# A change to a kernel

A Trainium2 kernel in raw Bass. Each change is traced through the code before it is run; then its result is given, and at the end why.

## The inputs

From the reference program:

~~~python
kernel_name = 'mk_decoder_preln_d1_seqx_r4_4a2bb2'
~~~

The reference program's inputs, by name, type and shape:

~~~text
x: float32 [16, 256, 256]
ctx_1024: float32 [16, 77, 256]
L0_attn_w_cq: float32 [256, 96]
L0_attn_g_qnorm: float32 [96]
L0_attn_w_dq_nope: float32 [96, 512]
L0_attn_w_dq_rope: float32 [96, 1024]
L0_attn_w_ckv: float32 [256, 32]
L0_attn_g_kvnorm: float32 [32]
L0_attn_w_dk_nope: float32 [32, 512]
L0_attn_w_dv: float32 [32, 512]
L0_attn_w_krope: float32 [256, 64]
L0_attn_w_imp: float32 [256, 1]
L0_attn_w_selk: float32 [256, 1536]
L0_attn_w_selv: float32 [256, 512]
L0_attn_w_wink: float32 [256, 1536]
L0_attn_w_winv: float32 [256, 512]
L0_attn_w_gate: float32 [256, 3]
L0_attn_w_proj: float32 [512, 256]
L0_xattn_Wq: float32 [256, 256]
L0_xattn_bq: float32 [256]
L0_xattn_Wk: float32 [256, 256]
L0_xattn_bk: float32 [256]
L0_xattn_Wv: float32 [256, 256]
L0_xattn_bv: float32 [256]
L0_xattn_Wo: float32 [256, 256]
L0_xattn_bo: float32 [256]
L0_ffn_w_gate: float32 [768, 256]
L0_ffn_w_up: float32 [768, 256]
L0_ffn_w_down: float32 [256, 768]
~~~

## The kernel

This version passes the check below. Parts that the changes do not touch are left out, as marked.

~~~python
from contextlib import ExitStack
import numpy as np
import concourse.bass as bass
from concourse import mybir
ALU = mybir.AluOpType
ACT = mybir.ActivationFunctionType
AX = mybir.AxisListType
F32 = mybir.dt.float32
BF16 = mybir.dt.bfloat16
P = 128
B, T, C = 16, 256, 256
TT, CT = T // P, C // P
HEADS, GROUP = 16, 4
GROUPS = HEADS // GROUP
PART = 32
# ... lines 16 to 18 left out
KEEP = 64
QL, KVL = 96, 32
LC = QL + KVL + 3
CTX = 77
XD = C // HEADS
XH = P // XD
INNER = 768
IT = INNER // P
# ... lines 27 to 43 left out
    def __init__(self, sem, per, first=0):
        self.sem, self.per, self.first = sem, per, first
    def wait(self, eng, b, k):
        assert k + self.first > 0
        eng.wait_ge(self.sem, b * self.per + k + self.first)
    def wait_all(self, eng, passes):
        eng.wait_ge(self.sem, passes * self.per + self.first)
def build(nc, io):
    with ExitStack() as outer:
        x1_dram = nc.dram_tensor("x1_scratch", (B, P, TT * C), F32, kind="Internal").ap()
        h_dram = nc.dram_tensor("h_scratch", (B, P, CT * T), F32, kind="Internal").ap()
        x2_dram = nc.dram_tensor("x2_scratch", (B, P, TT * C), F32, kind="Internal").ap()
# ... lines 56 to 61 left out
def self_attention(nc, io, x1_dram, ident, hmax):
    with ExitStack() as ctx:
# ... lines 64 to 67 left out
        def prime(eng, *signals):
            for s in signals:
                eng.sem_inc(s.sem, s.first)
# ... lines 71 to 80 left out
        w_proj = sb("w_proj", [P, GROUPS, C])
# ... lines 82 to 86 left out
        before = sb("before", [P, TT, T])
# ... lines 88 to 91 left out
        xin = sb("xin", [P, TT, C])
        xres = sb("x_residual", [P, TT, C])
# ... lines 94 to 97 left out
        xn = sb("xn", [P, TT, C])
# ... lines 99 to 131 left out
        x1 = sb("x1", [P, TT, C])
        ps = ctx.enter_context(nc.psum_tensor("ps", [P, 8, 512], F32))
# ... lines 134 to 152 left out
        s_xnT_ps = signal("xnT_ps", 1)
# ... lines 154 to 196 left out
        ahead = {
            4: ([], ["stats"]),
            6: ([], ["norm"]),
# ... lines 200 to 255 left out
        def _(sp):
            prime(sp, *s_group, s_out)
# ... lines 258 to 294 left out
        def _(pe):
            prime(pe, s_selT_ps)
            pe.wait_ge(s_w.sem, 16 * len(loads))
            pe.wait_ge(s_init.sem, 5)
            def normed_transposes(b):
# ... lines 300 to 303 left out
                m.then_inc(s_xnT_ps.sem, 1)
# ... lines 305 to 448 left out
            def projection(b):
                s_o.wait(pe, b, GROUPS)
                for i in range(TT):
                    for g in range(GROUPS):
                        m = pe.matmul(bO[:, i * C:(i + 1) * C], OT[:, g, i * P:(i + 1) * P], w_proj[:, g, :],
# ... lines 454 to 472 left out
        def _(act):
# ... lines 474 to 487 left out
            def take(todo):
                for b, step in todo:
                    if step == "xnT":
                        s_xnT_ps.wait(act, b, 1)
# ... lines 492 to 505 left out
                    elif step in ("value0", "value1", "value2", "value3", "value4"):
                        k = int(step[5:])
                        s_v_ps.wait(act, b, k + 1)
                        rows = KEEP if k == 4 else P
                        copy(V[0:rows, k, :], bM[0:rows, :], s_v)
# ... lines 511 to 546 left out
        def _(pool):
            prime(pool, s_rot)
# ... lines 549 to 555 left out
            def inverse_root(b, k, out, src, n, ready, done):
                ready.wait(pool, b, k)
                pool.tensor_tensor(out, src, minus_half[:, 0:n], ALU.pow).then_inc(done.sem, 1)
            def rotate(b, k, out, width):
                s_mul.wait(pool, b, k + 1)
                pool.tensor_tensor(out, rot1[:, :, 0:width], rot2[:, :, 0:width], ALU.add)\
                    .then_inc(s_rot.sem, 1)
            def take(todo):
                for b, step in todo:
                    if step == "stats":
                        inverse_root(b, 1, rstd[:, :], vareps[:, :], TT, s_ve, s_rstd)
                    elif step == "ms":
                        inverse_root(b, 4, rlat[:, :, :].rearrange("p a b -> p (a b)"),
# ... lines 569 to 580 left out
            def scale(b, h):
                s_coef.wait(pool, b, h + 1)
                pool.tensor_tensor(held[:, 1 + h % 2:2 + h % 2], minus_half[:, 0:1], minus_half[:, 1:2], ALU.add)
# ... lines 584 to 601 left out
        def _(dve):
            prime(dve, s_x1, s_xn)
# ... lines 604 to 607 left out
            def statistics(b):
# ... lines 609 to 616 left out
                dve.tensor_scalar(vareps[:, :], meanvar[:, :, 1], LN_EPS, None, ALU.add).then_inc(s_ve.sem, 1)
            def norm(b):
# ... lines 619 to 623 left out
            def mean_squares(b):
                s_lat.wait(dve, b, 1)
                s_rot.wait(dve, b, 0)
                for k, (i, n, a, z) in enumerate(latent_parts):
                    if k:
                        s_ms.wait(dve, b, k)
                    dve.tensor_tensor_reduce(sq[:, 0, 0:z - a], lat[:, i, a:z], lat[:, i, a:z],
                                             1.0 / (z - a), RMS_EPS, ALU.mult, ALU.add,
# ... lines 632 to 637 left out
            def own_importance(b):
                s_srow.wait(dve, b, 1)
                for i in range(TT):
                    dve.tensor_tensor_reduce(junk[:, i, 0:P], srow[:, i * P:(i + 1) * P], ident[:, :], 1.0,
                                             0.0, ALU.mult, ALU.add, scol[:, i:i + 1]).then_inc(s_rankop.sem, 1)
            def ties(b):
# ... lines 644 to 647 left out
                for i in range(TT):
                    s_rankop.wait(dve, b, 3 + i)
                    dve.tensor_tensor_reduce(junk[:, i, :], junk[:, i, :], before[:, i, :], 1.0, 0.0,
                                             ALU.mult, ALU.add, tie[:, i:i + 1]).then_inc(s_rankop.sem, 1)
            def larger(b):
# ... lines 653 to 656 left out
                for i in range(TT):
                    s_rankop.wait(dve, b, 7 + i)
                    dve.tensor_reduce(cnt[:, i:i + 1], junk[:, i, :], AX.X, ALU.add)\
                        .then_inc(s_rankop.sem, 1)
                for i in range(TT):
                    s_rankop.wait(dve, b, 9 + i)
                    dve.tensor_scalar(chosen[:, i:i + 1], cnt[:, i:i + 1], tie[:, i:i + 1], KEEP - 0.5,
                                      ALU.add, ALU.is_lt).then_inc(s_chosen.sem, 1)
# ... lines 665 to 690 left out
            takes = {"stats": statistics, "norm": norm, "ms": mean_squares, "nlat": normed_latents,
# ... lines 692 to 708 left out
                            .then_inc(s_gate.sem, 1)
                    elif step == "krope":
                        s_kr_ps.wait(dve, b, 1)
                        products(b, 0, halves, rope_k, T, scale=1.0 / HEADS)
                    elif isinstance(step, tuple) and step[1] != 1:
                        group_products(b, *step)
            def maxima(b, h):
                S = head_scores(h)
                s_s.wait(dve, b, h + 1)
                if h >= 2:
                    s_exp.wait(dve, b, 6 * (h - 1))
                m = nmax[:, h % 2, :]
                both = lambda at, n, apart: S[:, at:at + 2 * apart].rearrange("p (a k) -> p a k", k=apart)[:, :, 0:n]
                dve.tensor_reduce(m[:, 0:2], both(S1, T, T + KEEP), AX.X, ALU.max, negate=True)\
                    .then_inc(s_max.sem, 1)
                dve.tensor_reduce(m[:, 3:5], both(S0, P, P + KEEP), AX.X, ALU.max, negate=True)\
                    .then_inc(s_max.sem, 1)
                sel = S[:, S1 + T:S0 + P + KEEP].rearrange("p (a k) -> p a k", k=KEEP)
                dve.tensor_reduce(m[:, 2:6:3], sel[:, 0:8:7, :], AX.X, ALU.max, negate=True)\
                    .then_inc(s_max.sem, 1)
            def coefficients(b, h):
                s_exp.wait(dve, b, 6 * (h + 1))
                if h >= 2:
                    s_pn.wait(dve, b, 6 * (h - 1))
                if h == 0:
                    s_gate.wait(dve, b, 2)
                dve.reciprocal(rinv[:, h % 2, :], rsum[:, h % 2, :]).then_inc(s_rinv.sem, 1)
                s_rinv.wait(dve, b, h + 1)
                dve.tensor_tensor(coef[:, h % 2, :].rearrange("p (a k) -> p a k", a=2),
                                  rinv[:, h % 2, :].rearrange("p (a k) -> p a k", a=2),
                                  gate[:, :].unsqueeze(1).to_broadcast([P, 2, 3]), ALU.mult)\
                    .then_inc(s_coef.sem, 1)
            def evacuate(b, h):
                s_pt_ps.wait(dve, b, h + 1)
                dve.tensor_copy(PT[:, h % GROUP, 0:2 * T], b4).then_inc(s_pta.sem, 1)
            def row(b, nxt):
                for h in range(SLOTS):
                    take(steps(b, h, 0, nxt))
                    if h < HEADS:
                        maxima(b, h)
                    take(steps(b, h, 1, nxt))
                    if 1 <= h <= HEADS:
                        coefficients(b, h - 1)
                    if LAG <= h < HEADS + LAG:
                        evacuate(b, h - LAG)
                s_proj.wait(dve, b, 1)
                s_xres.wait(dve, b, 16)
                s_out.wait(dve, b, 0)
                dve.tensor_tensor(x1[:, :, :].rearrange("p a b -> p (a b)"), bO,
                                  xres[:, :, :].rearrange("p a b -> p (a b)"), ALU.add).then_inc(s_x1.sem, 1)
            take([(0, s) for s in first_row])
            with dve.Fori(0, B - 1) as b:
                row(b, True)
            row(B - 1, False)
def cross_attention(nc, io, x1_dram, h_dram, x2_dram, ident, hmax):
    with ExitStack() as ctx:
        def sb(name, shape, dt=F32):
            return ctx.enter_context(nc.sbuf_tensor(name, shape, dt))
        def two(name, shape):
            return [sb(name + "_%d" % r, shape) for r in range(2)]
        def signals(name, per=1, first=0):
            return [Signal(ctx.enter_context(nc.semaphore("s_%s_%d" % (name, r))), per, first)
                    for r in range(2)]
        def prime(eng, *pairs):
            for pair in pairs:
                for s in pair:
                    eng.sem_inc(s.sem, s.first)
        w_x = sb("w_x", [P, 4, CT, C])
        own16 = sb("own16", [P, XH])
        xb = sb("xb", [P, 2, CT])
        xrow = sb("xrow", [P, 2, C])
        minus_half = sb("minus_half2", [P, TT])
        x1 = two("x1", [P, TT, C])
        x1b = two("x1b", [P, TT, C])
        ctxT = two("ctxT", [P, CT, CTX])
        stats = two("stats2", [P, 2, TT, 6])
        meanvar = two("meanvar2", [P, 2, TT, 2])
        vareps = two("vareps2", [P, 2, TT])
        rstd = two("rstd2", [P, 2, TT])
        held = two("held2", [P, 1])
# ... lines 789 to 794 stand in the diff
        nmax2 = two("nmax2", [P, HEADS])
        P2 = two("P2", [P, TT, HEADS, CTX])
        rs2 = two("rs2", [P, TT, HEADS])
        ri2 = two("ri2", [P, TT, HEADS])
        PT2 = two("PT2", [P, HEADS, T])
        O2T = two("O2T", [P, CT, T])
        x2 = two("x2", [P, TT, C])
        hT = two("hT", [P, CT, T])
        hm = two("hm", [P, 1])
        ps = ctx.enter_context(nc.psum_tensor("ps_x", [P, 8, 512], F32))
        bank = lambda r, n: ps[:, 4 * r + n, :]
        loads = [(w_x, "w_x"), (own16, "own16"), (xb, "xb"), (xrow, "xrow")]
        s_w = ctx.enter_context(nc.semaphore("s_x_weights"))
        s_init = ctx.enter_context(nc.semaphore("s_x_init"))
        s_in = signals("x1_loaded", 32)
        s_ln = [signals("x_ln_ops_1", 5), signals("x_ln_ops_2", 5)]
# ... lines 811 to 819 stand in the diff
        s_q2 = signals("xq", 1)
        s_s2 = signals("xscores", 2)
        s_sub2 = signals("xshifted", 4)
        s_e2 = signals("xexp", 2)
        s_r2 = signals("xsum", 4)
# ... lines 825 to 831 stand in the diff
        s_hm = signals("h_max", 1)
        s_hmax = Signal(ctx.enter_context(nc.semaphore("s_h_running_max")), 2, first=1)
        s_out = signals("x_stored", 32, first=1)
        PAIRS = B // 2
        STAGES = 10
        def rows(eng, early, first, second):
            def period(old, new, nxt):
                for k in range(STAGES):
                    for row, stages in ((old, second), (new, first), (nxt, early)):
                        if row:
                            for step in stages.get(k, []):
                                step(*row)
            period(None, None, (0, 0))
            period(None, (0, 0), (0, 1))
            with eng.Fori(0, PAIRS - 1) as b:
                period((b, 0), (b, 1), (b + 1, 0))
                period((b, 1), (b + 1, 0), (b + 1, 1))
            period((PAIRS - 1, 0), (PAIRS - 1, 1), None)
            period((PAIRS - 1, 1), None, None)
        def tile(step, i):
            return lambda b, r: step(b, r, i)
        block = ctx.enter_context(nc.Block())
        @block.sync
        def _(sp):
            prime(sp, s_out)
            for tile, name in loads:
                dims = len(tile.shape)
                dst = tile[:, :] if dims == 2 else tile[:, :, :] if dims == 3 else tile[:, :, :, :]
                sp.dma_start(dst, io[name]).then_inc(s_w, 16)
            def load(b, r):
                s_x1b[r].wait(sp, b, 0)
                sp.dma_start(x1[r][:, :, :].rearrange("p a b -> p (a b)"),
                             x1_dram[bass.ds(2 * b + r, 1)].rearrange("o p c -> p (o c)"))\
                    .then_inc(s_in[r].sem, 16)
                s_kv_ps[r].wait(sp, b, 0)
                sp.dma_start(ctxT[r][:, :, :], io["ctxT"][bass.ds(2 * b + r, 1)].rearrange(
                    "o (i p) c -> p (o i) c", p=P)).then_inc(s_in[r].sem, 16)
            def store(b, r):
                s_x2[r].wait(sp, b, 1)
                sp.dma_start(x2_dram[bass.ds(2 * b + r, 1)].rearrange("o p c -> p (o c)"),
                             x2[r][:, :, :].rearrange("p a b -> p (a b)")).then_inc(s_out[r].sem, 16)
                s_xnT[1][r].wait(sp, b, 1)
                sp.dma_start(h_dram[bass.ds(2 * b + r, 1)].rearrange("o p c -> p (o c)"),
                             hT[r][:, :, :].rearrange("p a b -> p (a b)")).then_inc(s_out[r].sem, 16)
            for r in range(2):
                load(0, r)
            with sp.Fori(0, PAIRS - 1) as b:
                for r in range(2):
                    load(b + 1, r)
                    store(b, r)
            for r in range(2):
                store(PAIRS - 1, r)
            for r in range(2):
# ... lines 885 to 904 stand in the diff
                    s_o2[r].wait(pe, b, 0)
                for i in range(TT):
                    for c in range(CT):
                        m = pe.transpose(bank(r, 2)[:, c * T + i * P:c * T + (i + 1) * P],
                                         xn[r][:, k, i, c * P:(c + 1) * P], ident[:, :])
                m.then_inc(s_xnT_ps[k][r].sem, 1)
            def queries(b, r):
                s_xnT[0][r].wait(pe, b, 1)
                s_x2[r].wait(pe, b, 0)
                for f in range(CT):
                    for c in range(CT):
                        m = pe.matmul(bank(r, 3)[:, f * T:(f + 1) * T], w_x[:, 0, c, f * P:(f + 1) * P],
                                      xnT[r][:, c, :], start=(c == 0), stop=(c == CT - 1))
                m.then_inc(s_q2_ps[r].sem, 1)
            def scores(b, r, i):
                if i:
                    s_sub2[r].wait(pe, b, 2 * i)
# ... lines 922 to 928 stand in the diff
                        m = pe.matmul(bank(r, 2 * f + n)[:, 0:4 * CTX], q2[r][:, f, i * P:(i + 1) * P],
                                      Kbd[r][:, f, 4 * n:4 * n + 4, :].rearrange("p a b -> p (a b)"),
                                      start=True, stop=True)
                m.then_inc(s_s2[r].sem, 1)
            def probs_transposes(b, r, i):
                s_n2[r].wait(pe, b, i + 1)
                s_sub2[r].wait(pe, b, 4)
                for n in range(4):
                    k = 4 * i + n
                    if k >= 2:
                        s_t2[r].wait(pe, b, k - 1)
                    for m4 in range(4):
                        m = pe.transpose(bank(r, n % 2)[0:CTX, m4 * P:(m4 + 1) * P],
                                         P2[r][:, i, 4 * n + m4, :], ident[:, :])
# ... lines 943 to 948 stand in the diff
                        m = pe.matmul(bank(r, 2)[32 * j:32 * (j + 1), f * T:(f + 1) * T],
                                      Vz[r][:, pair, w, :, :].rearrange("p a b -> p (a b)"),
                                      PT2[r][0:CTX, 2 * pair + w, :], start=(w == 0 and f == 0), stop=(w == 1),
                                      skip_group_check=True)
                m.then_inc(s_o2_ps[r].sem, 1)
            def output(b, r):
                s_o2[r].wait(pe, b, 1)
                for i in range(TT):
                    for f in range(CT):
# ... lines 958 to 964 stand in the diff
        @block.scalar
        def _(act):
            prime(act, s_t2, s_o2, s_xnT[1])
            def copy(out, src, sig):
                act.activation(out, src, ACT.Copy).then_inc(sig.sem, 1)
            def normed(b, r, k):
                s_xnT_ps[k][r].wait(act, b, 1)
                if k:
                    s_out[r].wait(act, b, 0)
                copy((hT if k else xnT)[r][:, :, :].rearrange("p a b -> p (a b)"), bank(r, 2), s_xnT[k][r])
            def exps(b, r, i):
                s_sub2[r].wait(act, b, 2 * i + 2)
                p = P2[r][:, i, :, :].rearrange("p h k -> p (h k)")
                act.activation(p, p, ACT.Exp).then_inc(s_e2[r].sem, 1)
            def evacuate(b, r, i):
                for n in range(4):
                    s_t2_ps[r].wait(act, b, 4 * i + n + 1)
                    copy(PT2[r][0:CTX, 4 * n:4 * n + 4, i * P:(i + 1) * P],
                         bank(r, n % 2)[0:CTX, :].rearrange("p (h t) -> p h t", h=4), s_t2[r])
            def heads_out(b, r):
                s_o2_ps[r].wait(act, b, 1)
                copy(O2T[r][:, :, :].rearrange("p a b -> p (a b)"), bank(r, 2), s_o2[r])
            rows(act, {7: [tile(normed, 0)]},
                 {3: [tile(exps, 0)], 5: [tile(exps, 1)]},
                 {3: [tile(evacuate, 0)], 5: [tile(evacuate, 1)], 6: [heads_out], 9: [tile(normed, 1)]})
        @block.gpsimd
        def _(pool):
            prime(pool, s_x1b)
            for r in range(2):
                pool.memset(Vz[r][:, :, :, :, :], 0.0).then_inc(s_init, 1)
            pool.memset(minus_half[:, :], -0.5).then_inc(s_init, 1)
            pool.wait_ge(s_w, 16 * len(loads))
            pool.wait_ge(s_init, 3)
            def inverse_root(b, r, k):
                s_ln[k][r].wait(pool, b, 5)
                pool.tensor_tensor(rstd[r][:, k, :], vareps[r][:, k, :], minus_half[:, :], ALU.pow)\
                    .then_inc(s_rstd[k][r].sem, 1)
            def biased(b, r):
                s_in[r].wait(pool, b, 32)
                s_x2[r].wait(pool, b, 0)
                s_xn[0][r].wait(pool, b, 2)
                pool.tensor_tensor(x1b[r][:, :, :], x1[r][:, :, :],
                                   xrow[:, 1:2, :].to_broadcast([P, TT, C]), ALU.add)\
                    .then_inc(s_x1b[r].sem, 1)
            def blocks(b, r):
                s_kv[r].wait(pool, b, 1)
                for f in range(CT):
# ... lines 1012 to 1025 stand in the diff
            dve.sem_inc(s_hmax.sem, s_hmax.first)
            dve.wait_ge(s_w, 16 * len(loads))
            dve.wait_ge(s_init, 3)
            def statistics(b, r, k):
                src = (x2 if k else x1)[r]
                (s_x2 if k else s_in)[r].wait(dve, b, 1 if k else 32)
                for i in range(TT):
                    dve.bn_stats(stats[r][:, k, i, :], src[:, i, :]).then_inc(s_ln[k][r].sem, 1)
                s_ln[k][r].wait(dve, b, 2)
                dve.tensor_copy(held[r][:, 0:1], stats[r][:, k, 0, 0:1])
                for i in range(TT):
                    dve.bn_aggr(meanvar[r][:, k, i, :], stats[r][:, k, i, :]).then_inc(s_ln[k][r].sem, 1)
                s_ln[k][r].wait(dve, b, 4)
                dve.tensor_scalar(vareps[r][:, k, :], meanvar[r][:, k, :, 1], LN_EPS, None, ALU.add)\
                    .then_inc(s_ln[k][r].sem, 1)
            def norm(b, r, k):
                src = (x2 if k else x1)[r]
                s_rstd[k][r].wait(dve, b, 1)
                s_xnT_ps[k][r].wait(dve, b, 0)
                for i in range(TT):
                    dve.tensor_scalar(xn[r][:, k, i, :], src[:, i, :], meanvar[r][:, k, i, 0:1], rstd[r][:, k, i:i + 1],
                                      ALU.subtract, ALU.mult).then_inc(s_xn[k][r].sem, 1)
# ... lines 1048 to 1063 stand in the diff
                    m = dve.tensor_scalar(q2[r][:, f, :], bank(r, 3)[:, f * T:(f + 1) * T], xb[:, 0, f:f + 1],
                                          XD ** -0.5, ALU.add, ALU.mult)
                m.then_inc(s_q2[r].sem, 1)
            def shift(b, r, i):
                s_s2[r].wait(dve, b, i + 1)
                S = ps[:, 4 * r:4 * r + 4, 0:4 * CTX].rearrange("p f (h k) -> p f h k", k=CTX)
                dve.tensor_reduce(nmax2[r][:, :].rearrange("p (f h) -> p f h", f=4), S, AX.X, ALU.max,
                                  negate=True).then_inc(s_sub2[r].sem, 1)
                s_sub2[r].wait(dve, b, 2 * i + 1)
                dve.tensor_tensor(P2[r][:, i, :, :].rearrange("p (f h) k -> p f h k", f=4), S,
                                  nmax2[r][:, :].rearrange("p (f h) -> p f h", f=4).unsqueeze(3)
                                  .to_broadcast([P, 4, 4, CTX]), ALU.add).then_inc(s_sub2[r].sem, 1)
            def sums(b, r, i):
                s_e2[r].wait(dve, b, i + 1)
                dve.tensor_reduce(rs2[r][:, i, :], P2[r][:, i, :, :], AX.X, ALU.add).then_inc(s_r2[r].sem, 1)
                s_r2[r].wait(dve, b, 2 * i + 1)
                dve.reciprocal(ri2[r][:, i, :], rs2[r][:, i, :]).then_inc(s_r2[r].sem, 1)
            def residual(b, r):
                s_y2_ps[r].wait(dve, b, 1)
                s_x1b[r].wait(dve, b, 1)
                s_out[r].wait(dve, b, 0)
                dve.tensor_tensor(x2[r][:, :, :].rearrange("p a b -> p (a b)"), bank(r, 3),
                                  x1b[r][:, :, :].rearrange("p a b -> p (a b)"), ALU.add)\
                    .then_inc(s_x2[r].sem, 1)
            def largest(b, r):
                s_xn[1][r].wait(dve, b, 2)
                dve.tensor_reduce(hm[r][:, :], xn[r][:, 1, :, :].rearrange("p a b -> p (a b)"), AX.X, ALU.max,
                                  apply_absolute_value=True).then_inc(s_hm[r].sem, 1)
# ... lines 1092 to 1101 stand in the diff
            return ctx.enter_context(nc.sbuf_tensor(name, shape, dt))
        def signal(name, per=1, first=0):
            return Signal(ctx.enter_context(nc.semaphore("s_" + name)), per, first)
        def prime(eng, *signals):
            for s in signals:
                eng.sem_inc(s.sem, s.first)
        NB = INNER * C // P // BLK
        WC = INNER * C // P
        G = sb("G", [P, B, IT * T])
        wT = [sb("wgT", [P, CT, INNER]), sb("wuT", [P, CT, INNER]), sb("wdT", [P, IT, C])]
        wn = sb("wn", [P, WC])
        wq = sb("wq", [P, WC])
        wmax = sb("wmax", [P, NB])
        wscale = sb("wscale", [P, NB])
        winv = sb("winv", [P, NB])
        hin = sb("hin", [P, 2, CT * T])
        hq = sb("hq", [P, 2, CT * T])
        ubuf = sb("ubuf", [P, 2, IT * T])
        t1 = sb("t1", [P, IT * T])
        t2 = sb("t2", [P, IT * T])
        t3 = sb("t3", [P, IT * T])
        am = sb("am", [P, IT, 2])
        amc = sb("amc", [P, 2])
        held = sb("held3", [P, 1])
        run = sb("run", [P, 4])
        tot = sb("tot", [P, 5])
        sc = sb("sc", [P, 5])
        raw = sb("raw", [P, 5])
        inv = sb("inv", [P, 5])
        tmp = sb("tmp", [P, 5])
        xres = sb("xres", [P, 2, TT * C])
        yout = sb("yout", [P, 2, TT * C])
        ps = ctx.enter_context(nc.psum_tensor("ps2", [P, 8, 512], F32))
        GATE, UP, PROD, OUTQ, INP = range(5)
        s_wn = signal("w_loaded", 0)
        s_wop = signal("w_ops", 0)
        s_wt_ps = signal("wT_ps", 0)
        s_wt = signal("wT", 0)
        s_tot = signal("total_max", 0)
        s_sc = signal("scale_ops", 0)
        s_zero = signal("zeroed", 0)
        s_h = signal("h_loaded", 32)
        s_hr = signal("h_raised", 2, first=1)
        s_hq = signal("h_quantised", 2, first=1)
        s_gu_ps = signal("gu_ps", 2 * IT, first=1)
        s_gu = signal("gu_copied", 2 * IT, first=1)
        s_gum = signal("gu_max", 2 * IT, first=1)
        s_amc = signal("a_block_max", 2)
        s_run_a = signal("a_running", 2)
        s_ust = signal("u_stored", 32, first=1)
        s_gr = signal("g_raised", 1)
        s_gq = signal("g_quantised", 1)
        s_sig = signal("sigmoid", 1)
        s_sr = signal("sigmoid_raised", 1)
        s_sqz = signal("sigmoid_quantised", 1)
        s_gp = signal("g_product", 1, first=1)
        s_bm = signal("b_block_max", 1)
        s_run_b = signal("b_running", 1)
        s_u = signal("u_loaded", 16)
        s_ur = signal("u_raised", 1, first=1)
        s_uq = signal("u_quantised", 1)
        s_pr = signal("p_raised", 1)
        s_pq = signal("p_quantised", 1)
        s_op = signal("o_product", 1, first=1)
        s_cm = signal("c_block_max", 1)
        s_run_c = signal("c_running", 1)
        s_or = signal("o_raised", 2)
        s_oq = signal("o_quantised", 2)
        s_xr = signal("x_loaded2", 32)
        s_y_ps = signal("y_ps", 4, first=1)
        s_y = signal("y", 4, first=1)
        s_yst = signal("y_stored", 32, first=1)
        block = ctx.enter_context(nc.Block())
        names = ["ffn_gate", "ffn_up", "ffn_down"]
        def at_block(eng_block):
            return G[:, bass.ds(eng_block, 1), :].rearrange("p o c -> p (o c)")
        @block.sync
        def _(sp):
            prime(sp, s_ust, s_yst)
            for n, name in enumerate(names):
# ... lines 1182 to 1222 left out
        def _(pe):
            prime(pe, s_gu_ps, s_y_ps)
            for n in range(3):
                pe.wait_ge(s_wop.sem, 8 * (n + 1))
                rows, cols = ((IT, CT), (IT, CT), (CT, IT))[n]
                w = wq[:, :].rearrange("p (r c) -> p r c", r=rows)
                order = [(r, c) for c in range(cols) for r in range(rows)]
# ... lines 1230 to 1255 left out
            with pe.Fori(0, B // 2) as bb:
                for k in range(2):
                    s_oq.wait(pe, bb, k + 1)
                    for i in range(TT):
# ... lines 1260 to 1262 left out
                        for it in range(IT):
                            m = pe.matmul(ps[:, n, 0:C], (t2, t3)[k][:, it * T + i * P:it * T + (i + 1) * P],
# ... lines 1265 to 1269 left out
        def _(act):
            prime(act, s_gu, s_hr, s_ur)
# ... lines 1272 to 1312 left out
        def _(dve):
            prime(dve, s_gp, s_gum, s_hq, s_op, s_y)
            for n in range(3):
# ... lines 1316 to 1331 left out
                op(dve.tensor_scalar(wq[:, :], wq[:, :], MAGIC, None, ALU.add))
# ... lines 1333 to 1431 left out
            with dve.Fori(0, B // 2) as bb:
# ... lines 1433 to 1439 left out
                for k in range(2):
                    for i in range(TT):
                        s_y_ps.wait(dve, bb, 2 * k + i + 1)
                        dve.scalar_tensor_tensor(yout[:, k, i * C:(i + 1) * C], ps[:, 2 * k + i, 0:C],
                                                 sc[:, OUTQ:OUTQ + 1], xres[:, k, i * C:(i + 1) * C],
                                                 ALU.mult, ALU.add).then_inc(s_y.sem, 1)
def _layouts(i):
    f = np.float32
    def rows(w):
        return w.reshape(w.shape[0] // P, P, -1).transpose(1, 0, 2)
# ... lines 1450 to 1472 left out
    return {
        "x": a["x"],
        "ctxT": a["ctx_1024"].transpose(0, 2, 1),
        "w_lat": rows(np.concatenate([att("w_cq"), att("w_ckv"), att("w_gate")[:, GATE_ORDER]], axis=1)),
        "w_imp": rows(np.tile(att("w_imp"), (1, P))),
        "w_win": rows(split(att("w_wink"))),
        "w_sel": rows(split(att("w_selk"))),
        "w_winv": rows(att("w_winv")),
        "w_selv": rows(att("w_selv")),
# ... lines 1482 to 1484 left out
        "w_kr": rows(np.concatenate([np.tile(kr[:, :PART], (1, GROUP)), np.tile(kr[:, PART:], (1, GROUP))], 1)),
        "w_proj": rows(att("w_proj")),
        "w_x": np.stack([rows(xat(n).T) for n in ("Wq", "Wk", "Wv", "Wo")], axis=1),
# ... lines 1488 to 1495 left out
        "own16": (p[:, None] // XD == np.arange(XH)[None, :]).astype(f),
        "meanw": np.full((P, P), 1.0 / T, f),
        "xb": np.stack([xat("bq").reshape(CT, P).T, xat("bk").reshape(CT, P).T], axis=1),
        "xrow": np.stack([np.tile(xat("bv"), (P, 1)), np.tile(xat("bo"), (P, 1))], axis=1),
        "ident": np.eye(P, dtype=f),
        "ffn_gate": rows(a["L0_ffn_w_gate"]).reshape(P, -1),
        "ffn_up": rows(a["L0_ffn_w_up"]).reshape(P, -1),
        "ffn_down": rows(a["L0_ffn_w_down"]).reshape(P, -1),
    }
def kernel(**inputs):
# ... lines 1506 to 1511 left out
    io["out"] = nc.dram_tensor("out", (B, T, C), F32, kind="ExternalOutput").ap()
# ... lines 1513 to 1515 left out
~~~

## The check

Each version is built for the chip and then run in the instruction-level simulator with its race detector on. The run must end, and the outputs must be finite and agree with the reference within bounds. A version can fail by a data race, a semaphore race, a deadlock, NaN or inf, wrong values, a read of memory that it has not written, or a refusal by the build. The simulator fills memory that was never written with NaN and refuses most reads of bytes that still belong to an earlier tile. The race detector takes semaphore waits and drains, with what follows from them, as order. Queue order serves between TensorE's matmuls and transposes, except in the row-tile case below; on another engine it does not order a compute instruction's write after an earlier compute instruction's read, whatever the distance. It also counts as data races, when nothing orders them, two engines on one PSUM bank and 32-partition quadrant, reads included; two matmuls from different row tiles of one tiling mode into one bank and quadrant; and two Pool instructions in which different Q7 cores both read or both write the same 16 partitions, the cores being counted from each operand's start partition. A wait on an engine's compute instruction covers its earlier compute instructions. Most reads of SBUF or PSUM bytes last written under another tensor's name are refused, padding included.

## Change 1, to the kernel above

~~~diff
--- before.py
+++ after.py
@@ -789,6 +789,7 @@
         xn = two("xn2", [P, 2, TT, C])
         xnT = two("xnT2", [P, CT, T])
         kT2 = two("kT2", [P, CT, CTX])
+        v2 = two("v2", [CTX, C])
         Kbd = two("Kbd", [P, CT, XH, CTX])
         Vz = two("Vz", [CTX, HEADS // 2, 2, 2, XD])
         q2 = two("q2", [P, CT, T])
@@ -811,9 +812,9 @@
         s_rstd = [signals("x_rstd_1", 1), signals("x_rstd_2", 1)]
         s_xn = [signals("x_normed_1", 2), signals("x_normed_2", 2)]
         s_x1b = signals("x1_biased", 1, first=1)
-        s_kv_ps = signals("xkv_ps", 2, first=1)
+        s_kv_ps = signals("xkv_ps", 1, first=1)
         s_kv = signals("xkv", 2)
-        s_kbd = signals("xk_blocks", 1)
+        s_kbd = signals("xkv_blocks", 2)
         s_xnT_ps = [signals("xT_ps_1", 1, first=1), signals("xT_ps_2", 1, first=1)]
         s_xnT = [signals("xT_1", 1), signals("xT_2", 1, first=1)]
         s_q2_ps = signals("xq_ps", 1)
@@ -825,7 +826,7 @@
         s_n2 = signals("xprobs", 2)
         s_t2_ps = signals("xprobsT_ps", 8)
         s_t2 = signals("xprobsT", 8, first=1)
-        s_o2_ps = signals("xheads_ps", 1)
+        s_o2_ps = signals("xheads_ps", 1, first=1)
         s_o2 = signals("xheads_out", 1, first=1)
         s_y2_ps = signals("xproj_ps", 1)
         s_x2 = signals("x2", 1, first=1)
@@ -885,20 +886,21 @@
                 s_out[r].wait_all(sp, PAIRS)
         @block.tensor
         def _(pe):
-            prime(pe, s_kv_ps, *s_xnT_ps)
+            prime(pe, s_kv_ps, s_o2_ps, *s_xnT_ps)
             pe.wait_ge(s_w, 16 * len(loads))
             def context(b, r):
                 s_in[r].wait(pe, b, 32)
-                s_t2[r].wait(pe, b, 0)
+                s_x2[r].wait(pe, b, 0)
                 for f in range(CT):
                     for c in range(CT):
-                        m = pe.matmul(bank(r, 0)[:, f * P:f * P + CTX], w_x[:, 1, c, f * P:(f + 1) * P],
-                                      ctxT[r][:, c, :], start=(c == 0), stop=(c == CT - 1))
-                m.then_inc(s_kv_ps[r].sem, 1)
+                        pe.matmul(bank(r, 3)[:, f * P:f * P + CTX], w_x[:, 1, c, f * P:(f + 1) * P],
+                                  ctxT[r][:, c, :], start=(c == 0), stop=(c == CT - 1))
                 for c in range(CT):
-                    m = pe.matmul(bank(r, 1)[0:CTX, 0:C], ctxT[r][:, c, :], w_x[:, 2, c, :],
+                    m = pe.matmul(bank(r, 3)[0:CTX, T:T + C], ctxT[r][:, c, :], w_x[:, 2, c, :],
                                   start=(c == 0), stop=(c == CT - 1))
                 m.then_inc(s_kv_ps[r].sem, 1)
+            def context_read(b, r):
+                s_kv[r].wait(pe, b, 2)
             def transposes(b, r, k):
                 s_xn[k][r].wait(pe, b, 2)
                 if k == 0:
@@ -922,7 +924,7 @@
                 else:
                     s_q2[r].wait(pe, b, 1)
                     s_kbd[r].wait(pe, b, 1)
-                    s_kv[r].wait(pe, b, 2)
+                    s_t2[r].wait(pe, b, 0)
                     s_xnT[1][r].wait(pe, b, 0)
                 for f in range(CT):
                     for n in range(2):
@@ -943,6 +945,7 @@
                     m.then_inc(s_t2_ps[r].sem, 1)
             def values(b, r):
                 s_t2[r].wait(pe, b, 8)
+                s_kbd[r].wait(pe, b, 2)
                 for w in range(2):
                     for pair in range(HEADS // 2):
                         j, f = pair % 4, pair // 4
@@ -958,7 +961,7 @@
                         m = pe.matmul(bank(r, 3)[:, i * C:(i + 1) * C], O2T[r][:, f, i * P:(i + 1) * P],
                                       w_x[:, 3, f, :], start=(f == 0), stop=(f == CT - 1))
                 m.then_inc(s_y2_ps[r].sem, 1)
-            rows(pe, {6: [context], 7: [tile(transposes, 0)], 8: [queries]},
+            rows(pe, {2: [context], 6: [context_read], 7: [tile(transposes, 0)], 8: [queries]},
                  {0: [tile(scores, 0)], 4: [tile(scores, 1)]},
                  {3: [tile(probs_transposes, 0)], 5: [tile(probs_transposes, 1)], 6: [values], 7: [output],
                   9: [tile(transposes, 1)]})
@@ -1012,14 +1015,22 @@
                     m = pool.tensor_tensor(Kbd[r][:, f, :, :], kT2[r][:, f:f + 1, :].to_broadcast([P, XH, CTX]),
                                            own16[:, :].unsqueeze(2).to_broadcast([P, XH, CTX]), ALU.mult)
                 m.then_inc(s_kbd[r].sem, 1)
+            def value_pairs(b, r):
+                s_kv[r].wait(pool, b, 2)
+                s_o2_ps[r].wait(pool, b, 0)
+                pairs = lambda a, w: a.rearrange("p (a w d) -> p a w d", w=2, d=XD)[:, :, w, :]
+                for w in range(2):
+                    m = pool.tensor_tensor(Vz[r][:, :, w, w, :], pairs(v2[r][:, :], w),
+                                           pairs(xrow[0:CTX, 0, :], w), ALU.add)
+                m.then_inc(s_kbd[r].sem, 1)
             def normalise(b, r, i):
                 s_r2[r].wait(pool, b, 2 * i + 2)
                 pool.tensor_tensor(P2[r][:, i, :, :], P2[r][:, i, :, :],
                                    ri2[r][:, i, :].unsqueeze(2).to_broadcast([P, HEADS, CTX]), ALU.mult)\
                     .then_inc(s_n2[r].sem, 1)
-            rows(pool, {4: [tile(inverse_root, 0)], 6: [blocks]},
-                 {3: [biased]},
-                 {1: [tile(normalise, 0)], 2: [tile(normalise, 1)], 7: [tile(inverse_root, 1)]})
+            rows(pool, {4: [tile(inverse_root, 0), blocks], 6: [value_pairs]},
+                 {3: [biased], 6: [tile(normalise, 0)], 8: [tile(normalise, 1)]},
+                 {7: [tile(inverse_root, 1)]})
         @block.vector
         def _(dve):
             prime(dve, s_x2)
@@ -1048,16 +1059,10 @@
             def context(b, r):
                 s_kv_ps[r].wait(dve, b, 1)
                 for f in range(CT):
-                    m = dve.tensor_scalar(kT2[r][:, f, :], bank(r, 0)[:, f * P:f * P + CTX], xb[:, 1, f:f + 1],
+                    m = dve.tensor_scalar(kT2[r][:, f, :], bank(r, 3)[:, f * P:f * P + CTX], xb[:, 1, f:f + 1],
                                           None, ALU.add)
                 m.then_inc(s_kv[r].sem, 1)
-                s_kv_ps[r].wait(dve, b, 2)
-                for w in range(2):
-                    m = dve.tensor_tensor(
-                        Vz[r][:, :, w, w, :],
-                        bank(r, 1)[0:CTX, 0:C].rearrange("p (a w d) -> p a w d", w=2, d=XD)[:, :, w, :],
-                        xrow[0:CTX, 0, :].rearrange("p (a w d) -> p a w d", w=2, d=XD)[:, :, w, :], ALU.add)
-                m.then_inc(s_kv[r].sem, 1)
+                dve.tensor_copy(v2[r][:, :], bank(r, 3)[0:CTX, T:T + C]).then_inc(s_kv[r].sem, 1)
             def queries(b, r):
                 s_q2_ps[r].wait(dve, b, 1)
                 for f in range(CT):
@@ -1092,10 +1097,9 @@
                 s_hm[r].wait(dve, b, 1)
                 s_hmax.wait(dve, b, r)
                 dve.tensor_tensor(hmax[:, :], hmax[:, :], hm[r][:, :], ALU.max).then_inc(s_hmax.sem, 1)
-            rows(dve, {4: [tile(statistics, 0)], 6: [tile(norm, 0), context], 8: [queries]},
-                 {3: [tile(shift, 0)], 5: [tile(shift, 1)]},
-                 {1: [tile(sums, 0)], 2: [tile(sums, 1)], 7: [residual, tile(statistics, 1)],
-                  9: [tile(norm, 1), largest]})
+            rows(dve, {4: [tile(statistics, 0), context], 6: [tile(norm, 0)], 8: [queries]},
+                 {3: [tile(shift, 0)], 5: [tile(shift, 1)], 6: [tile(sums, 0), tile(sums, 1)]},
+                 {7: [residual, tile(statistics, 1)], 9: [tile(norm, 1), largest]})
 def feed_forward(nc, io, h_dram, x2_dram, u_dram, ident, hmax):
     with ExitStack() as ctx:
         def sb(name, shape, dt=F32):
~~~

### Trace

1. The hunks in order.
- Hunk 1 adds `v2`, two SBUF tensors of `[77, 256]` F32, 1 KiB per partition each.
- Hunk 2 gives `s_kv_ps` period 1 instead of 2, and renames `s_kbd` with period 2.
- Hunk 3 gives `s_o2_ps` `first=1`.
- Hunk 4 (PE) primes `s_o2_ps`, moves the `context` products from banks 0 and 1 to bank 3, changes the wait from `s_t2` to `s_x2`, drops one increment and adds `context_read`.
- Hunk 5 makes `scores` wait on `s_t2` in place of `s_kv`.
- Hunk 6 makes `values` also wait for `s_kbd` 2.
- Hunk 7 moves PE `context` from stage 6 to stage 2 of `early`, with `context_read` at 6.
- Hunk 8 (Pool) adds `value_pairs`, moves `blocks` to stage 4, and moves `normalise` from `second` to `first`, stages 6 and 8.
- Hunk 9 (DVE) reads bank 3 and copies the value product into `v2`.
- Hunk 10 (DVE) moves `context` to stage 4 and `sums` into `first`, stage 6.

2. Space: `v2` adds 2 KiB per partition in total. The declarations of this phase are printed only partly for the weights and earlier tensors, and the growth is small, so no sum is formed.

3. Operands. `tensor_copy(v2, bank(r, 3)[0:CTX, T:T + C])` is VectorE reading PSUM columns 256 to 511 and writing SBUF, one PSUM input. `value_pairs` runs on Pool with `v2`, `xrow` and `Vz`, all in SBUF, so the Trainium skill's rule that GPSIMD cannot touch PSUM is kept. The split `(a w d)` is 8 × 2 × 16 = 256, which matches C and `Vz[:, :, w, w, :]` of 8 × 16. `v2` is written whole by DVE before Pool's `s_kv[r].wait(pool, b, 2)` lets it be read.

4. Does bank 3 hold the three products? The key products take columns 0–76 and 128–204, and the value product takes 256–511, so they are disjoint within 512 columns. Each accumulation group ends before the next starts, so a later `start` that clears bits harms no open group. The Trainium skill says that only bits are cleared, not data. This closes.

5. Counts. `s_kv_ps` gets one prime and one increment per row; DVE waits b + 2, met after the last product, which covers the earlier PE ones. `s_kv` gets two increments per row: the last `kT2` operation and the `v2` copy. `s_kbd` gets one from `blocks` and one from `value_pairs`; `scores` waits 2b + 1 and `values` 2b + 2. `s_o2_ps` starts at 1; `heads_out` waits b + 2, after `values` of the row; `value_pairs` waits b + 1, met by the prime for b = 0. All agree.

6. The period structure decides the new waits. `period(old, new, nxt)` runs stage by stage, and within a stage old, new, nxt. The first trip of the loop has `period((0, 0), (0, 1), (1, 0))`: old and nxt share r = 0. The PE order there is:
- stage 0: `scores` 0 of (0, 1)
- stage 2: `context(1, 0)`
- stage 3: `probs_transposes` 0 of (0, 0)
- stage 4: `scores` 1 of (0, 1)
- stage 5: `probs_transposes` 1 of (0, 0)
- stage 6: `values(0, 0)`, then `context_read(1, 0)`
- stage 7: `output(0, 0)`, then `transposes` of (1, 0)
- stage 8: `queries(1, 0)`
- stage 9: second `transposes` of (0, 0).

7. Start-up. `context(0, 0)` in the first period waits `s_x2[0]` ≥ 0 + 0 + 1 = 1, and `prime(dve, s_x2)` supplies 1. DVE stage 4 reads bank 3, `context_read(0, 0)` waits `s_kv[0]` ≥ 2, and `queries(0, 0)` overwrites bank 3 at stage 8 only after that. In the second period `context(0, 1)` waits `s_x2[1]` ≥ 1, also primed. Its bank 3 is bank 7 of `ps`, which row (0, 0) does not use. Nothing is caught here.

8. Do the Pool and DVE moves stall the second period? DVE runs `shift` 0 of (0, 0) at 3, `statistics` and `context` of (0, 1) at 4, `shift` 1 at 5, both `sums` and then `norm(0, 1)` at 6. The `sums` need the two `exps` that ACT runs at stages 3 and 5, and those need the shifts. Pool's `blocks(0, 1)` at 4 needs DVE's `context` at 4. `normalise` 0 at 6 waits `s_r2` ≥ 2, and at 8 waits ≥ 4, both supplied at DVE stage 6. No circle appears among these.

9. Can `context(1, 0)` pass at stage 2 of the third period? Its wait is `s_x2[r].wait(pe, b, 0)` with b = 1: 1 × 1 + 0 + 1 = 2. The count holds the prime, 1. The printed source of the second is `residual(0, 0)`, which ends in `.then_inc(s_x2[r].sem, 1)` at DVE stage 7 of `second`, in this same period.

10. What does `residual(0, 0)` need? Its first wait is `s_y2_ps[r].wait(dve, b, 1)`, value 1 on `s_y2_ps[0]`. That comes from `m.then_inc(s_y2_ps[r].sem, 1)` in `output(0, 0)`, which is PE stage 7 of the third period. The PE queue stands at stage 2, in front of it. So PE waits for DVE, and DVE waits for an instruction queued behind PE's wait.

11. Could the row (0, 0) output have run a period earlier? In the second period (0, 0) is `new`, and PE's `first` holds only `scores`; `output` stands only in `second`. Could the other wait of `context` block first instead? `s_in[0]` ≥ 64 needs `load(1, 0)`, which waits `s_x1b[0]` ≥ 2, from `biased(0, 0)` in the second period, and `s_kv_ps[0]` ≥ 2, from `context(0, 0)`. Both are met, so the loads arrive and only `s_x2` holds PE. The same wait `s_x2[r].wait(pe, b, 0)` in `queries` stood behind `output` at stage 7, and the removed `s_t2` wait stood at stage 6, behind the old row's transposes; stage 2 has no such cover.

12. Could a race show before the stop? The `v2` and `kT2` overwrites that need ordering against Pool begin with b = 1, behind this `context`. In the periods before it, the `Vz` memsets precede `value_pairs` through `pool.wait_ge(s_init, 3)`, and bank 3 passes from PE to DVE by `s_kv_ps` and back by `s_kv`. `normalise` writes P2 after `sums` through `s_r2`. None is found in the printed lines.

13. Weighing: the circle of step 10 depends on no timing. PE at `context(1, 0)` needs `s_x2[0]` = 2, which only follows PE's own later `output(0, 0)`. It is met on every schedule in the first trip of the paired loop. The forecast is a deadlock, and no earlier race or refusal outranks it.

Verdict before the run: it deadlocks (chance of passing: 2 in 100).

### Result

The version deadlocked.

~~~text
DeadlockException: Deadlock detected!
simulate(): machine quiescent with 35 timeline(s) still parked — deadlock:
  core 0 I-3571: parked on SemWait { wait: SyncWait { sync_type: semaphore, id: 210, ant_name: Some("s_x2_0"), wait_mode: sem_ge_reg, wait_value: None, wait_reg: Some("PE_tmp_3568") }, receive_overhead_ns: 29 }
  core 0 I-3986: parked on SemWait { wait: SyncWait { sync_type: semaphore, id: 200, ant_name: Some("s_xprobsT_ps_0"), wait_mode: sem_ge_reg, wait_value: None, wait_reg: Some("Activation_tmp_3983") }, receive_overhead_ns: 8 }
  core 0 I-4188: parked on SemWait { wait: SyncWait { sync_type: semaphore, id: 174, ant_name: Some("s_xkv_0"), wait_mode: sem_ge_reg, wait_value: None, wait_reg: Some("Pool_tmp_4185") }, receive_overhead_ns: 35 }
  core 0 I-4361: parked on SemWait { wait: SyncWait { sync_type: semaphore, id: 172, ant_name: Some("s_xkv_ps_0"), wait_mode: sem_ge_reg, wait_value: None, wait_reg: Some("DVE_tmp_4358") }, receive_overhead_ns: 7 }
[cut]
~~~

## Trying a fix

Steps 9 and 10 found it: I-3571 is PE parked on `s_x2_0`. Semaphores 200, 174 and 172 belong to Activation, Pool and DVE, behind PE; the list is cut. Bank 3 is free once the old row's `shift` 1 ends, so the products belong behind `probs_transposes` 0, without `s_x2`.

~~~diff
--- before.py
+++ after.py
@@ -891,5 +891,4 @@
             def context(b, r):
                 s_in[r].wait(pe, b, 32)
-                s_x2[r].wait(pe, b, 0)
                 for f in range(CT):
                     for c in range(CT):
@@ -962,5 +961,5 @@
                                       w_x[:, 3, f, :], start=(f == 0), stop=(f == CT - 1))
                 m.then_inc(s_y2_ps[r].sem, 1)
-            rows(pe, {2: [context], 6: [context_read], 7: [tile(transposes, 0)], 8: [queries]},
+            rows(pe, {3: [context], 6: [context_read], 7: [tile(transposes, 0)], 8: [queries]},
                  {0: [tile(scores, 0)], 4: [tile(scores, 1)]},
                  {3: [tile(probs_transposes, 0)], 5: [tile(probs_transposes, 1)], 6: [values], 7: [output],
~~~

At stage 3 the old row's `s_sub2[r].wait(pe, b, 4)` precedes `context`, ordering its bank 3 writes after `shift`. DVE reads them at stage 4, and `context_read` precedes `output` at 7. The same `probs_transposes` waits on `s_n2`, which covers Pool's earlier read of `v2`; `kT2` is covered through `scores`. Counts and space stay the same. The risk is a race in reused buffers that the early stop hid, or one resting on left-out lines. Chance of passing: 88 in 100.

The patched version passed the check.

The pass confirms that the stop is gone and that the check finds no race in the reused bank 3, `v2` and `kT2`; the patched version was not run on a chip. The patch cures the fault. It gives up one stage of the earlier start: `context` now queues behind `probs_transposes` 0 of the old row, and so also behind its waits on Pool and ACT. The two hunks were not tested apart. By the printed lines the move to stage 3 is not needed for the order. In the first trip `scores` 0 of (0, 1), at stage 0, already waits on `s_q2[1]`, which DVE raises after `shift` 1 of (0, 0), and on `s_kbd[1]`, which Pool raises after `value_pairs(0, 0)`. Later periods repeat this, so dropping the `s_x2` wait alone may have been enough, but that was not run.

## Why change 1 failed

The deciding rule comes from the code: `rows` gives each engine one static queue, and a `wait` holds everything behind it, so no wait may need an increment that depends on a later instruction of the same queue. Before the change, `context` stood at stage 6 on `s_t2`, and the `s_x2` wait in `queries` followed `output`. A chip would hang too, since the waits themselves form the circle.

The trace in hindsight. Steps 9 and 10 hold and decided it. The run also shows DVE stopped on `s_xkv_ps_0`, before it reached the `residual` that step 10 follows, most likely in its own `context(1, 0)` at stage 4. The circle through that earlier wait is shorter, and step 10's chain remains true as a dependency. Step 11's doubt whether `s_in` would block first is settled by the message too. Step 12's search for races covers only what runs before the stop; the patched version passed beyond it. Step 2 is false in saying that this phase's declarations are printed only partly: those in `cross_attention` all stand in the kernel or in the first hunk, and only `ident` and `hmax`, made outside it, do not. The build reached simulation, so space did not refuse it.

To carry over. When a step moves to an earlier stage of a software pipeline, compute each of its waits for the first repeated row and check that every increment's chain does not pass through an instruction queued later on the same engine. For a reused bank, see that the moved step is ordered after the bank's last earlier reader, by a wait already ahead of it in the queue or by a new one. A wait on the row's final result can ask for more than that.
